# A change to a kernel

A Trainium2 kernel in raw Bass. Each change is traced through the code before it is run; then its result is given, and at the end why.

## The inputs

From the reference program:

~~~python
kernel_name = 'mk_vit_tower_d1_tok_img1024_r4_061dac'
~~~

The reference program's inputs, by name, type and shape:

~~~text
x: float32 [32, 3, 96, 96]
L0_tok_W: float32 [256, 768]
L0_tok_b: float32 [256]
L0_tok_cls_token: float32 [1, 1, 256]
L0_tok_pos_enc: float32 [1, 37, 256]
L0_attn_Wq: float32 [256, 256]
L0_attn_Wk: float32 [256, 256]
L0_attn_Wo: float32 [256, 256]
L0_attn_U_b: float32 [256, 64]
L0_attn_V_b: float32 [256, 64]
L0_attn_W_b: float32 [256, 64]
L0_attn_bias_b: float32 [256]
L0_attn_U_t: float32 [256, 64]
L0_attn_V_t: float32 [256, 64]
L0_attn_W_t: float32 [256, 64]
L0_attn_X_t: float32 [256, 64]
L0_attn_bias_t: float32 [256]
L0_attn_alpha: float32 []
L0_ffn_w_router: float32 [256, 8]
L0_ffn_b_router: float32 [8]
L0_ffn_w1: float32 [8, 256, 1024]
L0_ffn_b1: float32 [8, 1024]
L0_ffn_w2: float32 [8, 1024, 256]
L0_ffn_b2: float32 [8, 256]
~~~

## The kernel

This version passes the check below. Parts that the changes do not touch are left out, as marked.

~~~python
import concourse.bass as bass
from concourse import mybir
from contextlib import ExitStack
import numpy as np
B, CH, IMG, PATCH = 32, 3, 96, 16
NP_ = IMG // PATCH
T = NP_ * NP_ + 1
N = B * T
D = 256
KD = D // 128
R = 64
NE, F = 8, 1024
KF = F // 128
CAP = max(1, int(1.25 * N / NE))
SLOT_TILES = 2
PAIRS = KF // 2
SL = CAP + CAP % 2
# ... lines 18 to 20 left out
TT = TB * T
NT = -(-N // TT)
LAST = N - (NT - 1) * TT
KP = CH * PATCH * PATCH // 128
# ... lines 25 to 32 stand in the diff
PIECES = [(0, 1), (1, 3), (3, KP)]
SPLIT = (1, 2)
PARTED = (0,)
GROUP = GROUPS[0][1] * TT
EVEN = GROUP + GROUP % 2
# ... lines 38 to 40 left out
SC = NE * SLOT_TILES
PARTS = 3
EVEN_ROWS = 16
NOWHERE = 1000.0
# ... lines 45 to 64 stand in the diff
    whole = rows // EVEN_ROWS * EVEN_ROWS
    return [(0, whole), (whole, rows)] if whole < rows else [(0, rows)]
def blocks(a):
    return a.reshape(-1, 128, a.shape[-1]).transpose(1, 0, 2).reshape(128, -1)
def vit_block(nc, first, patches, const, vectors, attn, w1, w2, xrows, out):
# ... lines 70 to 72 left out
    with ExitStack() as ctx:
        def sb(name, shape, dt=f32):
            return ctx.enter_context(nc.sbuf_tensor(name, shape, dt))
        def sem(name):
# ... lines 77 to 88 stand in the diff
            return row.rearrange("p (a b n) -> p a b n", a=1, b=1).broadcast_to((TT, tiles, k, n))
        def spread(per_choice, tiles, n):
            return per_choice.rearrange("p t (k a) -> p t k a", a=1).broadcast_to((TT, tiles, 2, n))
# ... lines 92 to 96 left out
        b_router_s = vecs[0:TT, V_BR]
        att = sb("att", [128, A_X.stop])
        wq_s, wk_s, wo_t, v_cat, w_cat, u_cat, xt_pad = (
            wide(att[:, c]) for c in (A_WQ, A_WK, A_WO, A_V, A_W, A_U, A_X))
        first_t = sb("first_t", [128, KP, D + FIRST])
        tok_wt = first_t[:, :, 0:D]
        patch_t = sb("patch_t", [128, KP * (B * NP2 - FIRST)])
        tok_h, tok_l = (sb(n, [128, KP, D], f32r) for n in ("tok_h", "tok_l"))
# ... lines 105 to 114 stand in the diff
        h2 = sb("h2", [TT, NT, D])
        onehot = sb("onehot", [TT, NT, SL])
        rows_in = [sb(f"rows_in{q}", [ST, SLOT_TILES, D]) for q in range(2)]
# ... lines 118 to 123 left out
        m_a = sb("m_a", [128, KD, 2 * R])
        m_c = sb("m_c", [128, KD, 2 * R])
        m_h, m_l = (sb(n, [128, 3, KD, 2 * R], f32r) for n in ("m_h", "m_l"))
        uw = sb("uw", [128, D])
# ... lines 128 to 130 left out
        table = sb("table", [128, KD, T])
        wr_c = sb("wr_c", [128, KD, NE])
        mean_mat = sb("mean_mat", [128, 128])
# ... lines 134 to 140 stand in the diff
        nmr = sb("nmr", [TT, 2 * NT])
        logit = sb("logit", [TT, NT, NE])
# ... lines 143 to 148 left out
        chosen = sb("chosen", [TT, NT, NE], bf16)
        place0 = sb("place0", [TT, NT])
# ... lines 151 to 163 left out
        parts = sb("parts", [TT, NT, 2, PARTS], bf16)
# ... lines 165 to 170 left out
        coef = sb("coef", [ST, SC])
        b1_cur = [sb(f"b1_cur{q}", [128, KF]) for q in range(2)]
        b2_cur = [sb(f"b2_cur{q}", [128, KD]) for q in range(2)]
# ... lines 174 to 181 stand in the diff
        DOWN_BANKS = (4, 7)
        LAST_BANKS = (6, 5)
        const_in, attn_in, vec_in = sem("const_in"), sem("attn_in"), sem("vec_in")
        first_in = [sem(f"first_in{i}") for i in range(len(PIECES))]
        patch_in = [sem(f"patch_in{g}") for g in range(len(GROUPS))]
# ... lines 187 to 193 stand in the diff
        act_drained = sem("act_drained")
        dve_step = sem("dve_step")
        var_ready, std_ready = sem("var_ready"), sem("std_ready")
        stats1_ready, stats2_ready = sem("stats1_ready"), sem("stats2_ready")
        rows_stored = [sem(f"rows_stored{g}") for g in range(len(GROUPS))]
        out_stored = sem("out_stored")
        added = sem("added")
        out_free = sem("out_free")
        below_ready, exp_ready = sem("below_ready"), sem("exp_ready")
        coef_ready = sem("coef_ready")
        chosen_ready, weights_ready, weights_looked = sem("chosen_ready"), sem("weights_ready"), sem("weights_looked")
        w1_in = [sem(f"w1_in{q}") for q in range(2)]
        w2_in = [sem(f"w2_in{q}") for q in range(2)]
        onehot_ready, picked = sem("onehot_ready"), sem("picked")
        marks_ready, ids_looked, src_ready, dst_ready = (
            sem(n) for n in ("marks_ready", "ids_looked", "src_ready", "dst_ready"))
        gathered = [sem(f"gathered{q}") for q in range(2)]
        in_turned, buf_ready, half_ready = sem("in_turned"), sem("buf_ready"), sem("half_ready")
        up_done, hid_ready, down_done, out_t_ready = (
            sem(n) for n in ("up_done", "hid_ready", "down_done", "out_t_ready"))
        out_turned, out_s_ready = sem("out_turned"), sem("out_s_ready")
        logits_read, biases_ready = sem("logits_read"), sem("biases_ready")
# ... lines 216 to 245 stand in the diff
            a, b = PATCHES[g]
            return KP * (a * NP2 - FIRST), KP * (b * NP2 - FIRST)
        def tile_parts(a, b):
            return [(TT, a, b)] if b < NT else [(TT, a, NT - 1), (LAST, NT - 1, NT)]
        def group_cols(g):
            t0, n = GROUPS[g]
            return t0 * TT, min(N, (t0 + n) * TT)
        def group_width(g):
            c0, c1 = group_cols(g)
            return c1 - c0
# ... lines 256 to 259 left out
        def _(sp):
# ... lines 261 to 265 left out
            for g in range(1, len(GROUPS)):
                c0, c1 = patch_cols(g)
# ... lines 268 to 304 left out
        def _(pool):
            pool.memset(mean_mat[:, :], 1.0 / D).then_inc(pool_set, 1)
            pool.memset(zeros[:, :], 0.0).then_inc(pool_set, 1)
# ... lines 308 to 313 stand in the diff
                for s in range(SLOT_TILES):
                    c = e * SLOT_TILES + s
# ... lines 316 to 319 left out
            def add_out(e, q):
                if e == 0:
                    pool.wait_ge(out_stored, 16 * (len(SIZES) + len(GROUPS) * len(even_runs(TT)) + len(even_runs(LAST))))
# ... lines 323 to 343 left out
            add_out(NE - 1, (NE - 1) % 2)
        @block.scalar
# ... lines 346 to 383 stand in the diff
                    ins = copy(h2[0:LAST, NT - 1], p[0:LAST, whole * D:n * D])
                ins.then_inc(act_drained, 1)
            act.wait_ge(pool_set, 2)
            act.activation(idle[:, :], zeros[0:1, 0:1], ACT.Sqrt)
            for i, (a, b) in enumerate(PIECES):
                act.wait_ge(first_in[i], 16)
                copy(tok_h[:, a:b], tok_wt[:, a:b]).then_inc(tok_high, 1)
            def patches_high(g):
                act.wait_ge(patch_in[g], 16)
                for k in range(KP):
                    if g != SPLIT[0] and k < KP - 1:
                        act.wait_ge(patch_used, (SPLIT.index(g) - 1) * (KP - 1) + k + 1)
                    elif g != SPLIT[0]:
# ... lines 397 to 431 stand in the diff
            def hidden(e, q, pair):
                if pair == 0:
                    act.wait_ge(biases_ready, e + 1)
                act.wait_ge(up_done, e * PAIRS + pair + 1)
                for f in (2 * pair, 2 * pair + 1):
                    ins = act.activation(hid[:, f, :], bank(pair)[:, (f % 2) * SL:(f % 2 + 1) * SL], ACT.Gelu,
                                         bias=b1_cur[q][:, f:f + 1])
                ins.then_inc(hid_ready, 1)
            def weigh(e, q):
# ... lines 441 to 443 left out
                for s, size in enumerate(SIZES):
                    ins = act.activation(out_s[q][0:size, s, :], bank(6)[0:size, s * D:(s + 1) * D], ACT.Copy,
                                         scale=coef_cur[q][0:size, s:s + 1])
# ... lines 447 to 464 left out
            for s, size in enumerate(SIZES):
                act.wait_ge(out_turned, NE + s)
                act.activation(out_s[1][0:size, s, :], bank(LAST_BANKS[s])[0:size, 0:D], ACT.Copy,
# ... lines 468 to 519 stand in the diff
                dve.tensor_scalar(table[:, k, 1:T], vec_t[:, k, 1:T], vec_t[:, k, T + 1:T + 2], None, ALU.add)
            dve.tensor_tensor(table[:, :, 0:1], vec_t[:, :, 0:1], vec_t[:, :, T:T + 1], ALU.add)
            step(dve.tensor_copy(u_scale[R:, :], alpha_s[R:, :]))
            step(dve.tensor_copy(h_t[:, :, :].rearrange("p k (b t) -> p k b t", t=T)[:, :, :, 0],
                                 table[:, :, 0:1].broadcast_to((128, KD, B))))
            for i, (a, b) in enumerate(PIECES):
                dve.wait_ge(tok_high, i + 1)
                dve.tensor_tensor(tok_l[:, a:b], tok_wt[:, a:b], tok_h[:, a:b], ALU.subtract).then_inc(tok_split, 1)
            def patches_low(g):
                for k in range(KP):
                    dve.wait_ge(patch_high, SPLIT.index(g) * KP + k + 1)
                    dve.tensor_tensor(patch_l[:, k], raw_patches(g)[:, k], patch_h[:, k], ALU.subtract
                                      ).then_inc(patch_split, 1)
            def set_prefix():
                dve.wait_ge(const_in, 16)
                dve.tensor_copy(neg_prefix[:, :], cst[0:TT, C_NEG]).then_inc(prepared, 1)
            def choose(g):
                t0, n = CHOICES[g]
# ... lines 538 to 543 stand in the diff
                    ins = dve.max(top2[:, t], floored[:, t])
                step(ins)
                for t in tiles:
                    ins = dve.max_index(which[:, t], top2[:, t], floored[:, t])
                step(ins)
                step(dve.tensor_tensor(is_one[:, ts], grid(iota_slot[:, 0:NE], n, 2, NE), spread(which[:, ts, 0:2], n, NE),
                                       ALU.is_equal))
                dve.tensor_tensor(chosen[:, ts], is_one[:, ts, 0], is_one[:, ts, 1], ALU.add).then_inc(chosen_ready, 1)
            def add_up(n):
                c0, c1 = group_cols(n)
                p = filled(dve, "y", n)
                for k in range(KD):
# ... lines 556 to 608 stand in the diff
                    dve.tensor_scalar(uw[:, :], p[:, 0:D], u_scale[:, 0:1], None, ALU.mult)
# ... lines 610 to 615 stand in the diff
                    nb = b1_ - b0
                    for k in range(KD):
                        dst = h_t[:, k, b0 * T:b1_ * T].rearrange("p (b t) -> p b t", t=T)[:, :, 1:T]
# ... lines 619 to 650 stand in the diff
                dve.wait_ge(exp_ready, 1)
                dve.tensor_reduce(every[:, :], expd[:, :, 0:NE], AX.X, ALU.add)
# ... lines 653 to 742 left out
            for s, size in enumerate(SIZES):
                last_half(KD - 1, slice(s * ST, s * ST + size)).then_inc(out_t_ready, 1)
        @block.tensor
        def _(pe):
            def look_up(marks, dst):
                for t in range(NT):
                    r = rows_of(t)
                    for k in range(2):
                        ins = pe.matmul(dst, at_p[0:r, t, k, :], marks[0:r, t, k].rearrange("p c q -> p (c q)"),
                                        start=t + k == 0, stop=t == NT - 1 and k == 1)
# ... lines 753 to 780 stand in the diff
                        ins = pe.matmul(dst[:, 0:width], w[:, k, :], x[:, k, 0:width],
# ... lines 782 to 796 stand in the diff
                        for d in range(KD):
                            for k in range(KD):
# ... lines 799 to 801 left out
                elif kind == "uw":
                    pe.wait_ge(dve_step, 1)
                    pe.wait_ge(vec_in, 16)
                    pe.wait_ge(pool_set, 2)
# ... lines 806 to 813 left out
                elif kind == "proj":
                    nb = PATCHES[n][1] - PATCHES[n][0]
                    if n in SPLIT:
                        pe.wait_ge(tok_split, len(PIECES))
                        products = [(tok_h, patch_h), (tok_l, patch_h), (tok_h, patch_l)]
# ... lines 819 to 839 left out
                elif kind in ("norm1", "norm2"):
                    src = h_t if kind == "norm1" else h2_t
                    if kind == "norm1":
                        pe.wait_ge(const_in, 16)
                        pe.wait_ge(dve_step, 3)
                        drained(pe, "proj", n)
                    else:
                        drained(pe, "y", n)
                    t0, c = GROUPS[n]
                    for i in range(c):
# ... lines 850 to 853 left out
                        if kind == "norm2":
                            drained(pe, "uw", 0)
# ... lines 856 to 883 stand in the diff
                elif kind == "slots":
                    pe.wait_ge(prepared, 1)
                    t0, c = CHOICES[n]
                    own = chosen[:, t0:t0 + c].rearrange("p t e -> p (t e)")
# ... lines 888 to 906 stand in the diff
                for k in range(KD):
                    for s, size in enumerate(SIZES):
# ... lines 909 to 982 left out
        return np.concatenate([np.asarray(p) for p in parts], 1)
# ... lines 984 to 986 left out
    first = np.concatenate([a.reshape(128, KP, -1) for a in (tok_w, by_group[0])], 2).reshape(128, -1)
# ... lines 988 to 1006 left out
~~~

## The check

Each version is built for the chip and then run in the instruction-level simulator with its race detector on. The run must end, and the outputs must be finite and agree with the reference within bounds. A version can fail by a data race, a semaphore race, a deadlock, NaN or inf, wrong values, a read of memory that it has not written, or a refusal by the build. The simulator fills memory that was never written with NaN and refuses most reads of bytes that still belong to an earlier tile. The race detector takes semaphore waits and drains, with what follows from them, as order. Queue order serves between TensorE's matmuls and transposes, except in the row-tile case below; on another engine it does not order a compute instruction's write after an earlier compute instruction's read, whatever the distance. It also counts as data races, when nothing orders them, two engines on one PSUM bank and 32-partition quadrant, reads included; two matmuls from different row tiles of one tiling mode into one bank and quadrant; and two Pool instructions in which different Q7 cores both read or both write the same 16 partitions, the cores being counted from each operand's start partition. A wait on an engine's compute instruction covers its earlier compute instructions. Most reads of SBUF or PSUM bytes last written under another tensor's name are refused, padding included.

## Change 1, to the kernel above

~~~diff
--- before.py
+++ after.py
@@ -25,8 +25,7 @@
 GROUPS = [(0, 3), (3, 3), (6, 3), (9, 2)]
 KEEP_WARM = 3
 WARM_UP = 6
-CHOICES = [(0, 3), (3, 3), (6, 5)]
-MADE = [(0, 3), (3, 3), (6, 1), (7, 2), (9, 2)]
+CHOICES = [(0, 6), (6, 5)]
 PATCHES = [(t0 * TB, min(B, (t0 + n) * TB)) for t0, n in GROUPS]
 NP2 = T - 1
 FIRST = PATCHES[0][1] * NP2
@@ -45,20 +44,20 @@
 def layout(*widths):
     ends = np.cumsum(widths)
     return [slice(int(e - w), int(e)) for w, e in zip(widths, ends)]
-C_ID, C_TRI, C_NEG, C_IOTA, C_IDS, C_TRASH, C_LOW, C_EPS = layout(128, TT, TT, SL + 1, 2 * NT, SC, 1, 1)
+C_ID, C_SCALE, C_NEG, C_IOTA, C_IDS, C_TRASH, C_EPS = layout(128, T, TT, SL + 1, 2 * NT, SC, 1)
 A_WQ, A_WK, A_WO, A_V, A_W, A_U, A_X = layout(KD * D, KD * D, KD * D, *(4 * [KD * 2 * R]))
 V_VEC, V_B1, V_B2, V_WR, V_ALPHA, V_BR = layout(KD * VECS, NE * KF, NE * KD, KD * NE, 1, NE)
 def constants():
     c = np.zeros((128, C_EPS.stop), np.float32)
     c[:, C_ID] = np.eye(128)
     m, n = np.arange(TT)[:, None], np.arange(TT)[None, :]
-    c[:TT, C_TRI] = np.where((m // T == n // T) & (m <= n), 1.0 / (n % T + 1), 0.0)
+    count = np.arange(1, T + 1, dtype=np.float32)[None, :]
+    c[:, C_SCALE] = np.where(np.arange(128)[:, None] < R, 1.0 / count, 1.0 / (count * count))
     c[:TT, C_NEG] = np.where(m >= n, -1.0, 0.0)
     c[:, C_IOTA] = np.arange(SL + 1)
     p, t = np.arange(128)[:, None], np.arange(NT)[None, :]
     c[:, C_IDS] = np.stack([p + 1 + 0 * t, 0 * p + t], -1).reshape(128, -1)
     c[:, C_TRASH] = N + p + ST * (np.arange(SC)[None, :] % SLOT_TILES)
-    c[:, C_LOW] = np.arange(128)[:, None] < R
     c[:, C_EPS] = EPS
     return c
 def even_runs(rows):
@@ -77,12 +76,11 @@
             return ctx.enter_context(nc.semaphore(name))
         cst = sb("cst", [128, C_EPS.stop])
         ident = cst[:, C_ID]
-        tri = cst[0:TT, C_TRI]
+        scale = cst[:, C_SCALE]
         iota_slot = cst[0:TT, C_IOTA]
         ids = cst[0:TT, C_IDS]
         trash = cst[0:ST, C_TRASH]
         eps_col = cst[:, C_EPS]
-        low_rows = cst[:, C_LOW]
         def wide(ap, k=KD):
             return ap.rearrange("p (k n) -> p k n", k=k)
         def grid(row, tiles, k, n):
@@ -105,10 +103,10 @@
         patch_h, patch_l = (sb(n, [128, KP, FIRST], f32r) for n in ("patch_h", "patch_l"))
         h_t = sb("h_t", [128, KD, N])
         h2_t = sb("h2_t", [128, KD, N])
-        xn_t, zx_t = (sb(n, [128, KD, GROUP]) for n in ("xn_t", "zx_t"))
-        (xn_h, zx_h), (xn_l, zx_l) = (
-            [t[:, :, :].rearrange("p k n -> p (k n)")[:, m * KD * EVEN:(m + 1) * KD * EVEN].rearrange(
-                "p (k n) -> p k n", k=KD) for m in range(2)] for t in (patch_h, patch_l))
+        xn_t = [sb(f"xn_t{q}", [128, KD, GROUP]) for q in range(2)]
+        xn_h, xn_l = (t[:, :, :].rearrange("p k n -> p (k n)")[:, 0:KD * EVEN].rearrange("p (k n) -> p k n", k=KD)
+                      for t in (patch_h, patch_l))
+        same_image = sb("same_image", [128, GROUP])
         z_s = sb("z_s", [128, N])
         prod = sb("prod", [128, N])
         xn = sb("xn", [TT, NT, D])
@@ -134,7 +132,7 @@
         ones = sb("ones", [TT, TT], bf16)
         neg_prefix = sb("neg_prefix", [TT, TT], bf16)
         zeros = sb("zeros", [ST, D])
-        bn = sb("bn", [TT, 5, 6])
+        bn = sb("bn", [TT, 2 * NT, 6])
         mv = sb("mv", [TT, 2 * NT, 2])
         rstd = sb("rstd", [TT, 2 * NT])
         std = sb("std", [TT, 2 * NT])
@@ -174,8 +172,6 @@
         coef_cur = [sb(f"coef_cur{q}", [ST, SLOT_TILES]) for q in range(2)]
         idle = sb("idle", [1, 1])
         ps = ctx.enter_context(nc.psum_tensor("ps", [128, 8 * 512], f32))
-        def slot(u):
-            return ps[:, IN_SLOT[u] * 1024:(IN_SLOT[u] + 1) * 1024]
         def bank(b):
             return ps[:, b * 512:(b + 1) * 512]
         ID_BANK, WEIGHT_BANK = 5, 6
@@ -187,7 +183,8 @@
         pool_set = sem("pool_set")
         tok_high, tok_split = sem("tok_high"), sem("tok_split")
         patch_high, patch_split = sem("patch_high"), sem("patch_split")
-        m_high, zx_high = sem("m_high"), sem("zx_high")
+        m_high, m_split, xn_high = sem("m_high"), sem("m_split"), sem("xn_high")
+        z_summed, scaled, pool_step = sem("z_summed"), sem("scaled"), sem("pool_step")
         patch_used = sem("patch_used")
         psum_filled = sem("psum_filled")
         dve_drained = sem("dve_drained")
@@ -216,30 +213,52 @@
         slots_known = sem("slots_known")
         prepared = sem("prepared")
         A, B_, C, E = range(len(GROUPS))
-        UNITS = [("proj", A, "dve"), ("mac", 0, "act"), ("uw", 0, "dve"), ("proj", B_, "dve"), ("norm1", A, "act"),
-                 ("proj", C, "dve"), ("xn_t", A, "dve"), ("zx_t", A, "act"), ("norm1", B_, "act"),
-                 ("proj", E, "dve"), ("z", A, "act"), ("ac", A, "dve"), ("xn_t", B_, "dve"), ("zx_t", B_, "act"),
-                 ("norm1", C, "act"), ("y", A, "dve"), ("z", B_, "act"), ("ac", B_, "dve"),
-                 ("xn_t", C, "dve"), ("zx_t", C, "act"), ("norm1", E, "act"), ("norm2", A, "act"),
-                 ("y", B_, "dve"), ("z", C, "act"), ("ac", C, "dve"), ("xn_t", E, "dve"), ("zx_t", E, "act"),
-                 ("y", C, "dve"), ("slots", 0, "dve"), ("z", E, "act"), ("ac", E, "dve"), ("norm2", B_, "act"),
-                 ("y", E, "dve"), ("norm2", C, "act"), ("norm2", E, "act"), ("slots", 1, "dve"), ("slots", 2, "dve")]
-        UNITS = [(kind, n, "dve" if kind == "zx_t" and n in PARTED else reader) for kind, n, reader in UNITS]
+        UNITS = [("proj", A, 0), ("mac", 0, 1), ("uw", 0, 2), ("proj", B_, 3), ("norm1", A, 0), ("proj", C, 2),
+                 ("norm1", B_, 3), ("xn_t", A, 0), ("proj", E, 1), ("zc", A, 3), ("norm1", C, 2), ("norm1", E, 0),
+                 ("xn_t", B_, 1), ("a", A, 3), ("zc", B_, 1), ("y", A, 3), ("xn_t", C, 2), ("a", B_, 1),
+                 ("norm2", A, 3), ("xn_t", E, 1), ("y", B_, 2), ("zc", C, 1), ("norm2", B_, 2), ("zc", E, 1),
+                 ("a", C, 0), ("a", E, 1), ("y", C, 3), ("y", E, 1), ("norm2", C, 1), ("slots", 0, None),
+                 ("norm2", E, 0), ("slots", 1, None)]
         PLACE = {(kind, n): u for u, (kind, n, _) in enumerate(UNITS)}
-        IN_SLOT = [u % 4 for u in range(len(UNITS))]
-        PICK_SLOT = IN_SLOT[PLACE["z", E]]
-        for unit, before in ((("norm2", C), ("ac", E)), (("norm2", E), ("y", E)),
-                             (("slots", 1), ("norm2", B_)), (("slots", 2), ("norm2", B_))):
-            IN_SLOT[PLACE[unit]] = IN_SLOT[PLACE[before]]
+        PICK_SLOT, SIDE_SLOT = 3, 2
+        DVE_ORDER = [("proj", A), ("uw", 0), ("stats1", A), ("rstd1", A), ("proj", B_), ("stats1", B_), ("rstd1", B_),
+                     ("proj", C), ("xn_low", A), ("proj", E), ("sums", A), ("stats1", C), ("stats1", E), ("rstd1", C),
+                     ("prod", A), ("sums", B_), ("add_up", A), ("rstd1", E), ("prod", B_), ("stats2", A), ("rstd2", A),
+                     ("add_up", B_), ("sums", C), ("stats2", B_), ("sums", E), ("prod", C), ("rstd2", B_), ("prod", E),
+                     ("add_up", C), ("add_up", E), ("choose", 0), ("stats2", C), ("place", 0), ("stats2", E),
+                     ("rstd2", C), ("rstd2", E), ("choose", 1), ("place", 1), ("count", 0), ("count", 1)]
+        ACT_ORDER = [("mac", 0), ("root1", A), ("m_high", 0), ("norm1", A), ("root1", B_), ("xn_high", A), ("norm1", B_),
+                     ("xn_copy", B_), ("root1", C), ("norm1", C), ("root1", E), ("xn_copy", C), ("norm1", E),
+                     ("xn_copy", E), ("root2", A), ("norm2", A), ("root2", B_), ("norm2", B_), ("root2", C), ("root2", E),
+                     ("rows2", C), ("rows2", E), ("keep2", C), ("keep2", E)]
+        LAST_READ = {"proj": "proj", "uw": "uw", "zc": "sums", "a": "prod", "y": "add_up", "slots": "count",
+                     "mac": "mac", "norm1": "norm1"}
+        def last_read(kind, n):
+            if kind == "xn_t":
+                return ("xn_low", n) if n in PARTED else ("xn_copy", n)
+            if kind == "norm2":
+                return ("keep2", n) if n in (C, E) else ("norm2", n)
+            return LAST_READ[kind], n
+        READS = [last_read(kind, n) for kind, n, _ in UNITS]
+        DVE_READS = [step for step in DVE_ORDER if step in READS]
+        ACT_READS = [step for step in ACT_ORDER if step in READS]
+        def drained(eng, kind, n):
+            step = last_read(kind, n)
+            if step in DVE_READS:
+                eng.wait_ge(dve_drained, DVE_READS.index(step) + 1)
+            else:
+                eng.wait_ge(act_drained, ACT_READS.index(step) + 1)
+        def nth(order, kinds, step):
+            return [s for s in order if s[0] in kinds].index(step) + 1
+        def slot(kind, n):
+            s = UNITS[PLACE[kind, n]][2]
+            return ps[:, s * 1024:(s + 1) * 1024]
+        def slots_at(n):
+            return ps[0:TT, SIDE_SLOT * 1024 + 880 + n * 64:SIDE_SLOT * 1024 + 880 + n * 64 + CHOICES[n][1] * NE]
         pick_slot = wide(ps[:, PICK_SLOT * 1024:(PICK_SLOT + 1) * 1024])[:, :, 0:SL]
-        def drained(eng, kind, n):
-            u = PLACE[kind, n]
-            reader = UNITS[u][2]
-            eng.wait_ge(act_drained if reader == "act" else dve_drained,
-                        sum(1 for v in UNITS[:u + 1] if v[2] == reader))
         def filled(eng, kind, n):
             eng.wait_ge(psum_filled, PLACE[kind, n] + 1)
-            return slot(PLACE[kind, n])
+            return slots_at(n) if kind == "slots" else slot(kind, n)
         def rows_of(t):
             return TT if t < NT - 1 else LAST
         def patch_cols(g):
@@ -308,6 +327,28 @@
             pool.memset(u_scale[:, :], 1.0).then_inc(pool_set, 1)
             pool.memset(ones[:, :], 1.0).then_inc(pool_set, 1)
             pool.memset(logit[:, NT - 1:NT], 0.0).then_inc(pool_set, 1)
+            def by_image(ap):
+                return ap.rearrange("p (b t) -> p b t", t=T)
+            images = by_image(same_image[:, :])
+            pool.memset(images[:, :, 0:1], 0.0).then_inc(pool_set, 1)
+            pool.memset(images[:, :, 1:T], 1.0).then_inc(pool_set, 1)
+            def per_image(rows, n):
+                return scale[rows].rearrange("p (b t) -> p b t", b=1).broadcast_to((128 - R, n, T))
+            pool.wait_ge(const_in, 16)
+            pool.tensor_copy(by_image(z_s[0:R, :]), per_image(slice(0, R), B)).then_inc(pool_step, 1)
+            for m, factor in enumerate((m_a, m_c, xt_pad)):
+                pool.wait_ge(m_high, m + 1)
+                pool.tensor_tensor(m_l[:, m], factor[:, :, :], m_h[:, m], ALU.subtract).then_inc(m_split, 1)
+            pool_steps = 1
+            for n in (A, B_, C):
+                c0, c1 = group_cols(n)
+                pool.wait_ge(z_summed, nth(DVE_ORDER, ("sums",), ("sums", n)))
+                pool.tensor_tensor(by_image(z_s[R:, c0:c1]), by_image(z_s[R:, c0:c1]),
+                                   per_image(slice(R, 128), (c1 - c0) // T), ALU.mult).then_inc(pool_step, 1)
+                pool_steps += 1
+                pool.wait_ge(pool_step, pool_steps)
+                drained(pool, "zc", n)
+                pool.tensor_tensor(prod[:, c0:c1], prod[:, c0:c1], z_s[:, c0:c1], ALU.mult).then_inc(scaled, 1)
             def gather(e, q):
                 if e > SLOT_TILES:
                     pool.wait_ge(in_turned, e - 2)
@@ -346,38 +387,28 @@
         def _(act):
             def copy(dst, src):
                 return act.activation(dst, src, ACT.Copy)
-            stds = [0]
-            def take_roots(t0, t1, base):
-                stds[0] += 1
-                act.wait_ge(var_ready, stds[0])
-                for r, a, b in tile_parts(t0, t1):
+            def take_roots(kind, g):
+                base = 0 if kind == "root1" else NT
+                act.wait_ge(var_ready, nth(DVE_ORDER, ("stats1", "stats2"), ("stats1" if kind == "root1" else "stats2", g)))
+                for r, a, b in tile_parts(GROUPS[g][0], sum(GROUPS[g])):
                     ins = act.activation(std[0:r, base + a:base + b], mv[0:r, base + a:base + b, 1], ACT.Sqrt,
                                          bias=eps_col[0:r])
                 ins.then_inc(std_ready, 1)
-            def norm1(g):
-                take_roots(GROUPS[g][0], sum(GROUPS[g]), 0)
-                act.wait_ge(stats1_ready, g + 1)
-                p = slot(PLACE["norm1", g])
+            def normalise(p, g, base):
                 t0, n = GROUPS[g]
                 for i in range(n):
                     t = t0 + i
                     r = rows_of(t)
                     ins = act.activation(xn[0:r, t], p[0:r, i * D:(i + 1) * D], ACT.Identity,
-                                         bias=nmr[0:r, t:t + 1], scale=rstd[0:r, t:t + 1])
-                ins.then_inc(act_drained, 1)
-            def norm2(g):
-                if g < 3:
-                    c = CHOICES[g]
-                    take_roots(c[0], sum(c), NT)
-                    act.wait_ge(stats2_ready, g + 1)
+                                         bias=nmr[0:r, base + t:base + t + 1], scale=rstd[0:r, base + t:base + t + 1])
+                return ins
+            def rows2(g):
+                act.wait_ge(stats2_ready, nth(DVE_ORDER, ("rstd2",), ("rstd2", g)))
                 drained(act, "xn_t", g)
-                p = slot(PLACE["norm2", g])
+                normalise(slot("norm2", g), g, NT)
+            def keep2(g):
+                p = slot("norm2", g)
                 t0, n = GROUPS[g]
-                for i in range(n):
-                    t = t0 + i
-                    r = rows_of(t)
-                    act.activation(xn[0:r, t], p[0:r, i * D:(i + 1) * D], ACT.Identity,
-                                   bias=nmr[0:r, NT + t:NT + t + 1], scale=rstd[0:r, NT + t:NT + t + 1])
                 whole = n - (t0 + n == NT)
                 ins = copy(h2[:, t0:t0 + whole], p[0:TT, 0:whole * D].rearrange("p (t d) -> p t d", t=whole))
                 if whole < n:
@@ -397,35 +428,37 @@
                         act.wait_ge(psum_filled, PLACE["proj", g - 1] + 1)
                     copy(patch_h[:, k], raw_patches(g)[:, k]).then_inc(patch_high, 1)
             patches_high(SPLIT[0])
-            for kind, n, reader in UNITS:
-                if kind == "zx_t" and n in PARTED:
-                    p = filled(act, kind, n).rearrange("p (k s) -> p k s", k=KD)
-                    w = group_width(n)
-                    copy(zx_h[:, :, 0:w], p[:, :, 0:w]).then_inc(zx_high, 1)
-                if reader != "act":
-                    continue
+            for kind, n in ACT_ORDER:
                 if kind == "mac":
                     p = filled(act, kind, n)
                     copy(m_a[:, :, :], p[:, 0:256].rearrange("p (k r) -> p k r", k=KD))
                     copy(m_c[:, :, :], p[:, 256:512].rearrange("p (k r) -> p k r", k=KD)).then_inc(act_drained, 1)
                     patches_high(SPLIT[1])
                     act.wait_ge(const_in, 16)
+                elif kind in ("root1", "root2"):
+                    take_roots(kind, n)
+                elif kind == "m_high":
+                    drained(act, "mac", 0)
+                    for m, factor in enumerate((m_a, m_c, xt_pad)):
+                        copy(m_h[:, m], factor[:, :, :]).then_inc(m_high, 1)
                 elif kind == "norm1":
-                    norm1(n)
-                    if n == A:
-                        drained(act, "mac", 0)
-                        for m, factor in enumerate((m_a, m_c, xt_pad)):
-                            copy(m_h[:, m], factor[:, :, :]).then_inc(m_high, 1)
-                elif kind == "zx_t":
-                    p = filled(act, kind, n).rearrange("p (k s) -> p k s", k=KD)
+                    act.wait_ge(stats1_ready, nth(DVE_ORDER, ("rstd1",), ("rstd1", n)))
+                    normalise(slot("norm1", n), n, 0).then_inc(act_drained, 1)
+                elif kind == "xn_high":
+                    p = filled(act, "xn_t", n).rearrange("p (k s) -> p k s", k=KD)
                     w = group_width(n)
-                    copy(zx_t[:, :, 0:w], p[:, :, 0:w]).then_inc(act_drained, 1)
-                elif kind == "z":
-                    c0, c1 = group_cols(n)
-                    p = filled(act, kind, n)
-                    act.activation(z_s[:, c0:c1], p[:, 0:c1 - c0], ACT.Identity, bias=low_rows).then_inc(act_drained, 1)
+                    copy(xn_h[:, :, 0:w], p[:, :, 0:w]).then_inc(xn_high, 1)
+                elif kind == "xn_copy":
+                    p = filled(act, "xn_t", n).rearrange("p (k s) -> p k s", k=KD)
+                    w = group_width(n)
+                    copy(xn_t[n % 2][:, :, 0:w], p[:, :, 0:w]).then_inc(act_drained, 1)
                 elif kind == "norm2":
-                    norm2(n)
+                    rows2(n)
+                    keep2(n)
+                elif kind == "rows2":
+                    rows2(n)
+                elif kind == "keep2":
+                    keep2(n)
             act.wait_ge(below_ready, 1)
             act.activation(expd[:, :, :], below[:, :, :], ACT.Exp).then_inc(exp_ready, 1)
             act.activation(idle[:, :], eps_col[0:1], ACT.Gelu)
@@ -468,52 +501,41 @@
                                scale=coef_cur[1][0:size, s:s + 1]).then_inc(out_s_ready, 1)
         @block.vector
         def _(dve):
-            steps, stds = [0], [0]
+            steps = [0]
             def step(ins):
                 steps[0] += 1
                 ins.then_inc(dve_step, 1)
                 dve.wait_ge(dve_step, steps[0])
-            def read_logits(groups):
-                for g in groups:
-                    t0, c = GROUPS[g]
-                    for r, a, b in tile_parts(t0, t0 + c):
-                        raw = slot(PLACE["norm2", g])[0:r, 3 * D + (a - t0) * NE:3 * D + (b - t0) * NE]
-                        ins = dve.tensor_tensor(logit[0:r, a:b], raw.rearrange("p (t e) -> p t e", e=NE),
-                                                rstd[0:r, NT + a:NT + b].rearrange("p (t a) -> p t a", a=1
-                                                                                   ).broadcast_to((r, b - a, NE)), ALU.mult)
+            def stats(kind, g):
+                base, unit = (0, "norm1") if kind == "stats1" else (NT, "norm2")
+                t0, n = GROUPS[g]
+                p = filled(dve, unit, g)
+                for i in range(n):
+                    r = rows_of(t0 + i)
+                    ins = dve.bn_stats(bn[0:r, base + t0 + i], p[0:r, i * D:(i + 1) * D])
                 step(ins)
-                t0, t1 = GROUPS[groups[0]][0], sum(GROUPS[groups[-1]])
-                dve.tensor_tensor(logit[:, t0:t1], logit[:, t0:t1],
-                                  b_router_s.rearrange("p (a e) -> p a e", a=1).broadcast_to((TT, t1 - t0, NE)),
-                                  ALU.add).then_inc(logits_read, 1)
-            def stats(groups, base, ready, read_rest=None, meanwhile=None):
-                tiles = [(g, i) for g in groups for i in range(GROUPS[g][1])]
-                for b, (g, i) in enumerate(tiles):
-                    if i == 0:
-                        p = filled(dve, "norm2" if base else "norm1", g)
-                    r = rows_of(GROUPS[g][0] + i)
-                    ins = dve.bn_stats(bn[0:r, b], p[0:r, i * D:(i + 1) * D])
-                step(ins)
-                for b, (g, i) in enumerate(tiles):
-                    t = GROUPS[g][0] + i
-                    ins = dve.bn_aggr(mv[0:rows_of(t), base + t], bn[0:rows_of(t), b])
+                for i in range(n):
+                    ins = dve.bn_aggr(mv[0:rows_of(t0 + i), base + t0 + i], bn[0:rows_of(t0 + i), base + t0 + i])
                 ins.then_inc(var_ready, 1)
-                stds[0] += 1
-                parts = tile_parts(GROUPS[groups[0]][0], sum(GROUPS[groups[-1]]))
-                if meanwhile is not None:
-                    meanwhile()
-                dve.wait_ge(std_ready, stds[0])
+            def spread_rows(kind, g):
+                base = 0 if kind == "rstd1" else NT
+                dve.wait_ge(std_ready, nth(ACT_ORDER, ("root1", "root2"), ("root1" if kind == "rstd1" else "root2", g)))
+                parts = tile_parts(GROUPS[g][0], sum(GROUPS[g]))
                 for r, a, b in parts:
                     ins = dve.reciprocal(rstd[0:r, base + a:base + b], std[0:r, base + a:base + b])
                 step(ins)
-                if read_rest is not None:
-                    read_rest(groups)
+                if kind == "rstd2":
+                    for r, a, b in parts:
+                        raw = slot("norm2", g)[0:r, 3 * D + (a - GROUPS[g][0]) * NE:3 * D + (b - GROUPS[g][0]) * NE]
+                        dve.tensor_tensor(logit[0:r, a:b], raw.rearrange("p (t e) -> p t e", e=NE),
+                                          rstd[0:r, NT + a:NT + b].rearrange("p (t a) -> p t a", a=1
+                                                                             ).broadcast_to((r, b - a, NE)), ALU.mult)
                 for r, a, b in parts:
                     ins = dve.scalar_tensor_tensor(nmr[0:r, base + a:base + b], mv[0:r, base + a:base + b, 0], -1.0,
                                                    rstd[0:r, base + a:base + b], ALU.mult, ALU.mult)
-                ins.then_inc(ready, 1)
+                ins.then_inc(stats1_ready if kind == "rstd1" else stats2_ready, 1)
             dve.wait_ge(vec_in, 16)
-            dve.wait_ge(pool_set, 5)
+            dve.wait_ge(pool_set, 7)
             step(dve.scalar_tensor_tensor(bias_s[:, :], vec_t[:, :, T + 3], alpha_s, vec_t[:, :, T + 2],
                                           ALU.mult, ALU.add))
             for k in range(KD):
@@ -538,6 +560,9 @@
                 tiles = range(t0, t0 + n)
                 ts = slice(t0, t0 + n)
                 top1 = largest[:, ts].rearrange("p (t a) -> p t a", a=1).broadcast_to((TT, n, NE))
+                dve.wait_ge(stats2_ready, nth(DVE_ORDER, ("rstd2",), ("rstd2", (B_, E)[g])))
+                step(dve.tensor_tensor(logit[:, ts], logit[:, ts],
+                                       b_router_s.rearrange("p (a e) -> p a e", a=1).broadcast_to((TT, n, NE)), ALU.add))
                 step(dve.tensor_reduce(largest[:, ts], logit[:, ts], AX.X, ALU.max))
                 step(dve.scalar_tensor_tensor(floored[:, ts], top1, FLOOR, logit[:, ts], ALU.add, ALU.max))
                 for t in tiles:
@@ -556,53 +581,48 @@
                     ins = dve.scalar_tensor_tensor(h2_t[:, k, c0:c1], p[:, k * 512:k * 512 + c1 - c0], bias_o[:, k:k + 1],
                                                    h_t[:, k, c0:c1], ALU.add, ALU.add)
                 ins.then_inc(dve_drained, 1)
-            first_slots = iota_slot[:, 1:SL + 1].rearrange("p (a s) -> p a s", a=1)
-            def place(g, p):
+            def slots_of(g):
+                return slots_at(g).rearrange("p (t e) -> p t e", e=NE)
+            def place(g):
                 t0, n = CHOICES[g]
                 ts = slice(t0, t0 + n)
-                step(dve.scalar_tensor_tensor(place0[:, ts], p[:, :, 0], 1.0, chosen[:, ts, 0], ALU.add, ALU.mult))
-                for a, c in MADE:
-                    if t0 <= a < t0 + n:
-                        dve.tensor_tensor(onehot[:, a:a + c], first_slots.broadcast_to((TT, c, SL)),
-                                          place0[:, a:a + c].rearrange("p (t a) -> p t a", a=1).broadcast_to((TT, c, SL)),
-                                          ALU.is_equal).then_inc(onehot_ready, 1)
+                filled(dve, "slots", g)
+                step(dve.scalar_tensor_tensor(place0[:, ts], slots_of(g)[:, :, 0], 1.0, chosen[:, ts, 0], ALU.add, ALU.mult))
+                for t in range(t0, t0 + n):
+                    dve.tensor_scalar(onehot[:, t], iota_slot[:, 1:SL + 1], place0[:, t:t + 1], None, ALU.is_equal
+                                      ).then_inc(onehot_ready, 1)
+            def count(g):
+                t0, n = CHOICES[g]
+                ts = slice(t0, t0 + n)
                 dve.tensor_tensor(by_expert[:, ts], is_one[:, ts],
-                                  p.rearrange("p t (a e) -> p t a e", a=1).broadcast_to((TT, n, 2, NE)),
+                                  slots_of(g).rearrange("p t (a e) -> p t a e", a=1).broadcast_to((TT, n, 2, NE)),
                                   ALU.mult).then_inc(dve_drained, 1)
-            def know_slots(g):
                 drained(dve, "slots", g)
-                ts = slice(CHOICES[g][0], sum(CHOICES[g]))
                 dve.tensor_reduce(slot_of[:, ts], by_expert[:, ts], AX.X, ALU.add).then_inc(slots_known, 1)
                 dve.wait_ge(slots_known, g + 1)
-            def place_counts(g):
-                c = CHOICES[g][1]
-                place(g, filled(dve, "slots", g)[0:TT, 0:c * NE].rearrange("p (t e) -> p t e", e=NE))
-            for kind, n, reader in UNITS:
-                if (kind, n) == ("proj", SPLIT[0]):
-                    patches_low(SPLIT[1])
-                if kind == "norm1":
-                    stats([n], 0, stats1_ready)
-                    if n == A:
-                        for m, factor in enumerate((m_a, m_c, xt_pad)):
-                            dve.wait_ge(m_high, m + 1)
-                            dve.tensor_tensor(m_l[:, m], factor[:, :, :], m_h[:, m], ALU.subtract)
-                    continue
-                if kind == "norm2":
-                    if n < 2:
-                        stats([n], NT, stats2_ready, read_logits, (lambda: add_up(E)) if n == 1 else None)
-                    elif n == 3:
-                        stats([2, 3], NT, stats2_ready, read_logits, lambda: place_counts(1))
-                    if n != 2:
-                        dve.wait_ge(logits_read, min(n, 2) + 1)
-                        choose(min(n, 2))
-                    if n == 3:
-                        know_slots(1)
-                    continue
-                if reader != "dve":
-                    continue
-                if kind == "mac":
-                    pass
-                elif kind == "uw":
+            def running_sums(n):
+                c0, c1 = group_cols(n)
+                p = filled(dve, "zc", n)
+                w = c1 - c0
+                dve.tensor_tensor_scan(z_s[R:, c0:c1], same_image[R:, 0:w], p[R:, 0:w], 0.0, ALU.mult, ALU.add
+                                       ).then_inc(z_summed, 1)
+                dve.tensor_tensor_scan(prod[:, c0:c1], same_image[:, 0:w], p[:, 512:512 + w], 0.0, ALU.mult, ALU.add
+                                       ).then_inc(dve_drained, 1)
+            def multiply(n):
+                c0, c1 = group_cols(n)
+                if n == E:
+                    z = z_s[R:, c0:c1].rearrange("p (b t) -> p b t", t=T)
+                    dve.wait_ge(z_summed, nth(DVE_ORDER, ("sums",), ("sums", n)))
+                    step(dve.tensor_tensor(z, z, scale[R:].rearrange("p (b t) -> p b t", b=1).broadcast_to(
+                        (128 - R, (c1 - c0) // T, T)), ALU.mult))
+                    drained(dve, "zc", n)
+                    step(dve.tensor_tensor(prod[:, c0:c1], prod[:, c0:c1], z_s[:, c0:c1], ALU.mult))
+                else:
+                    dve.wait_ge(scaled, (A, B_, C).index(n) + 1)
+                p = filled(dve, "a", n)
+                dve.tensor_tensor(prod[:, c0:c1], p[:, 0:c1 - c0], prod[:, c0:c1], ALU.mult).then_inc(dve_drained, 1)
+            for kind, n in DVE_ORDER:
+                if kind == "uw":
                     set_prefix()
                     patches_low(SPLIT[0])
                     p = filled(dve, kind, n)
@@ -610,6 +630,7 @@
                     for k in range(KD):
                         dve.tensor_tensor(wr_c[:, k], wr_s[:, k], p[:, 264:264 + NE], ALU.subtract)
                     dve.tensor_copy(bias_o[:, :], p[:, 256:256 + KD]).then_inc(dve_drained, 1)
+                    patches_low(SPLIT[1])
                 elif kind == "proj":
                     p = filled(dve, kind, n)
                     b0, b1_ = PATCHES[n]
@@ -619,32 +640,27 @@
                         src = p[:, k * 512:k * 512 + nb * NP2].rearrange("p (b t) -> p b t", t=NP2)
                         ins = dve.tensor_tensor(dst, src, table[:, k:k + 1, 1:T].broadcast_to((128, nb, NP2)), ALU.add)
                     ins.then_inc(dve_drained, 1)
-                elif kind == "xn_t":
+                elif kind in ("stats1", "stats2"):
+                    stats(kind, n)
+                elif kind in ("rstd1", "rstd2"):
+                    spread_rows(kind, n)
+                elif kind == "xn_low":
                     w = group_width(n)
-                    p = filled(dve, kind, n).rearrange("p (k s) -> p k s", k=KD)[:, :, 0:w]
-                    if n in PARTED:
-                        step(dve.tensor_copy(xn_h[:, :, 0:w], p))
-                        dve.tensor_tensor(xn_l[:, :, 0:w], p, xn_h[:, :, 0:w], ALU.subtract).then_inc(dve_drained, 1)
-                    else:
-                        dve.tensor_copy(xn_t[:, :, 0:w], p).then_inc(dve_drained, 1)
-                elif kind == "zx_t":
-                    w = group_width(n)
-                    p = filled(dve, kind, n).rearrange("p (k s) -> p k s", k=KD)[:, :, 0:w]
-                    dve.wait_ge(zx_high, PARTED.index(n) + 1)
-                    dve.tensor_tensor(zx_l[:, :, 0:w], p, zx_h[:, :, 0:w], ALU.subtract).then_inc(dve_drained, 1)
-                elif kind == "ac":
-                    c0, c1 = group_cols(n)
-                    p = filled(dve, kind, n)
-                    drained(dve, "z", n)
-                    step(dve.tensor_tensor(z_s[:, c0:c1], p[:, 512:512 + c1 - c0], z_s[:, c0:c1], ALU.mult))
-                    dve.tensor_tensor(prod[:, c0:c1], p[:, 0:c1 - c0], z_s[:, c0:c1], ALU.mult).then_inc(dve_drained, 1)
-                elif kind == "y":
-                    if n != E:
-                        add_up(n)
-                elif kind == "slots":
-                    if n != 1:
-                        place_counts(n)
-                        know_slots(n)
+                    p = filled(dve, "xn_t", n).rearrange("p (k s) -> p k s", k=KD)[:, :, 0:w]
+                    dve.wait_ge(xn_high, PARTED.index(n) + 1)
+                    dve.tensor_tensor(xn_l[:, :, 0:w], p, xn_h[:, :, 0:w], ALU.subtract).then_inc(dve_drained, 1)
+                elif kind == "sums":
+                    running_sums(n)
+                elif kind == "prod":
+                    multiply(n)
+                elif kind == "add_up":
+                    add_up(n)
+                elif kind == "choose":
+                    choose(n)
+                elif kind == "place":
+                    place(n)
+                elif kind == "count":
+                    count(n)
             def per_token(c, n):
                 return c.rearrange("p (t a) -> p t a", a=1).broadcast_to((TT, NT, n))
             def weigh_tokens():
@@ -753,28 +769,27 @@
                 return ins
             def pick(g):
                 if g == 0:
-                    drained(pe, "z", E)
+                    drained(pe, "y", C)
                 t0, c = CHOICES[g]
                 for t in range(t0, t0 + c):
                     for m, (first, _n) in enumerate(GROUPS):
                         if t == first:
                             drained(pe, "norm2", m)
-                    for m, (first, _n) in enumerate(MADE):
-                        if t == first:
-                            pe.wait_ge(onehot_ready, m + 1)
+                    pe.wait_ge(onehot_ready, t + 1)
                     r = rows_of(t)
                     for k in range(KD):
                         ins = pe.matmul(pick_slot[:, k, :], xn[0:r, t, k * 128:(k + 1) * 128],
                                         onehot[0:r, t, :], start=t == 0, stop=t == NT - 1)
                 return ins
             def keep_warm(products):
-                spare = slot(PLACE["slots", 1])[:, 512:640]
+                drained(pe, "norm2", B_)
+                spare = slot("norm2", B_)[:, 0:128]
                 for _ in range(products):
                     pe.matmul(spare, mean_mat[:, :], mean_mat[:, :], start=True, stop=True)
-            def factor_product(dst, n, m, factor, src, src_h, src_l):
-                products = [(factor, src)]
+            def factor_product(dst, n, m, factor):
+                products = [(factor, xn_t[n % 2])]
                 if n in PARTED:
-                    products = [(m_h[:, m], src_h), (m_l[:, m], src_h), (m_h[:, m], src_l)]
+                    products = [(m_h[:, m], xn_h), (m_l[:, m], xn_h), (m_h[:, m], xn_l)]
                 width = EVEN if n in PARTED else group_width(n)
                 for i, (w, x) in enumerate(products):
                     for k in range(KD):
@@ -782,15 +797,15 @@
                                         start=i + k == 0, stop=i == len(products) - 1 and k == KD - 1)
                 return ins
             def claim(u):
-                before = [v for v in range(u) if IN_SLOT[v] == IN_SLOT[u]]
-                if before:
+                before = [v for v in range(u) if UNITS[v][2] == UNITS[u][2]]
+                if before and UNITS[u][2] is not None:
                     drained(pe, *UNITS[before[-1]][:2])
             pe.wait_ge(pool_set, 1)
             for _ in range(WARM_UP):
-                pe.matmul(slot(PLACE["uw", 0])[:, 0:128], mean_mat[:, :], mean_mat[:, :], start=True, stop=True)
-            for u, (kind, n, _reader) in enumerate(UNITS):
+                pe.matmul(slot("uw", 0)[:, 0:128], mean_mat[:, :], mean_mat[:, :], start=True, stop=True)
+            for u, (kind, n, _slot) in enumerate(UNITS):
                 claim(u)
-                p = slot(u)
+                p = slots_at(n) if kind == "slots" else slot(kind, n)
                 if kind == "mac":
                     pe.wait_ge(attn_in, 16)
                     for m, (w, v) in enumerate(((wq_s, v_cat), (wk_s, w_cat))):
@@ -856,28 +871,25 @@
                             for k in range(KD):
                                 ins = pe.matmul(p[0:r, 3 * D + i * NE:3 * D + (i + 1) * NE], src[:, k, cols], wr_c[:, k, :],
                                                 start=k == 0, stop=k == KD - 1)
-                elif kind in ("xn_t", "zx_t"):
+                elif kind == "xn_t":
                     drained(pe, "norm1", n)
                     t0, c = GROUPS[n]
                     for i in range(c):
                         r = rows_of(t0 + i)
                         for k in range(KD):
-                            dst = p[:, k * 512 + i * TT:k * 512 + i * TT + r]
-                            src = xn[0:r, t0 + i, k * 128:(k + 1) * 128]
-                            if kind == "xn_t":
-                                ins = pe.transpose(dst, src, ident[0:r, 0:r])
-                            else:
-                                ins = pe.matmul(dst, src, tri[0:r, 0:r], start=True, stop=True)
-                elif kind == "z":
-                    drained(pe, "zx_t", n)
-                    ins = factor_product(p[:, 0:512], n, 2, xt_pad, zx_t, zx_h, zx_l)
-                elif kind == "ac":
+                            ins = pe.transpose(p[:, k * 512 + i * TT:k * 512 + i * TT + r],
+                                               xn[0:r, t0 + i, k * 128:(k + 1) * 128], ident[0:r, 0:r])
+                elif kind == "zc":
                     drained(pe, "xn_t", n)
-                    factor_product(p[:, 0:512], n, 0, m_a, xn_t, xn_h, xn_l)
-                    ins = factor_product(p[:, 512:1024], n, 1, m_c, zx_t, zx_h, zx_l)
+                    if n in PARTED:
+                        pe.wait_ge(m_split, 3)
+                    factor_product(p[:, 0:512], n, 2, xt_pad)
+                    ins = factor_product(p[:, 512:1024], n, 1, m_c)
+                elif kind == "a":
+                    ins = factor_product(p[:, 0:512], n, 0, m_a)
                 elif kind == "y":
                     c0, c1 = group_cols(n)
-                    drained(pe, "ac", n)
+                    drained(pe, "a", n)
                     for k in range(KD):
                         ins = pe.matmul(p[:, k * 512:k * 512 + c1 - c0], uw[:, k * 128:(k + 1) * 128], prod[:, c0:c1],
                                         start=True, stop=True)
@@ -888,19 +900,16 @@
                     if n:
                         pe.wait_ge(chosen_ready, n)
                     for t in range(t0):
-                        pe.matmul(p[0:TT, 0:c * NE], ones[:, :], chosen[:, t:t + 1].broadcast_to((TT, c, NE)),
-                                  start=t == 0, stop=False)
+                        pe.matmul(p, ones[:, :], chosen[:, t:t + 1].broadcast_to((TT, c, NE)), start=t == 0, stop=False)
                     pe.wait_ge(chosen_ready, n + 1)
-                    pe.matmul(p[0:TT, 0:c * NE], neg_prefix[:, :], own, start=t0 == 0, stop=False)
+                    pe.matmul(p, neg_prefix[:, :], own, start=t0 == 0, stop=False)
                     for lag in range(c):
-                        ins = pe.matmul(p[0:TT, lag * NE:c * NE], ones[:, :], own[:, 0:(c - lag) * NE],
+                        ins = pe.matmul(p[:, lag * NE:c * NE], ones[:, :], own[:, 0:(c - lag) * NE],
                                         start=False, stop=lag == c - 1)
                 ins.then_inc(psum_filled, 1)
                 if (kind, n) == ("norm2", E):
                     pick(0)
                 if (kind, n) == ("slots", 1):
-                    pick(1)
-                if (kind, n) == ("slots", 2):
                     keep_warm(KEEP_WARM)
             def turn_in(e, q):
                 pe.wait_ge(gathered[q], 16 * (e + q))
~~~

### Trace

1. Hunks in order.
- CHOICES becomes (0,6),(6,5); MADE goes.
- Constants: C_TRI and C_LOW go, C_SCALE (T=37 columns) arrives.
- Buffers: two `xn_t`, `same_image`, a larger `bn`; `zx_*` go.
- New semaphores: `m_split`, `xn_high`, `z_summed`, `scaled`, `pool_step`.
- UNITS carries explicit PSUM slots (slot s = banks 2s, 2s+1); DVE_ORDER and ACT_ORDER arrive; `slots_at` lies inside slot 2; PICK_SLOT=3.
- Pool: `same_image`, `z_s[0:R]`, `m_l`, scaling of `z_s` and `prod`.
- ACT: roots, normalise and keep split into steps.
- DVE: stats split, scans, `multiply`, `place`, `count`.
- PE: `zc`, `a`, `pick`, `keep_warm`, `slots`.

2. Sizes. N=32·37=1184, CAP=SL=185. GROUPS covers 11 tiles, so TT=111, LAST=74, GROUP=333, EVEN=334.
Unit indices: 0 projA/0, 1 mac/1, 2 uw/2, 3 projB/3, 4 n1A/0, 5 projC/2, 6 n1B/3, 7 xtA/0, 8 projE/1, 9 zcA/3, 10 n1C/2, 11 n1E/0, 12 xtB/1, 13 aA/3, 14 zcB/1, 15 yA/3, 16 xtC/2, 17 aB/1, 18 n2A/3, 19 xtE/1, 20 yB/2, 21 zcC/1, 22 n2B/2, 23 zcE/1, 24 aC/0, 25 aE/1, 26 yC/3, 27 yE/1, 28 n2C/1, 29 slots0, 30 n2E/0, 31 slots1.

3. Are the drain counts right? DVE_READS: projA 1, uw 2, projB 3, projC 4, xn_lowA 5, projE 6, sumsA 7, prodA 8, sumsB 9, addA 10, prodB 11, addB 12, sumsC 13, sumsE 14, prodC 15, prodE 16, addC 17, addE 18, count0 19, count1 20. Each of these steps increments `dve_drained` once. ACT_READS: mac, n1A, n1B, xcB, n1C, xcC, n1E, xcE, n2A, n2B, keepC, keepE; one increment each. Counts agree.

4. Does a wait cycle exist? ACT xn_copyB needs unit 12, whose claim is projE (DVE 6); unit 10 needs projC, unit 11 needs xn_lowA, unit 9 needs n1B, earlier on ACT. ACT root1C needs stats1C, after sumsA and unit 10. root1E needs stats1E (unit 11), before rstd1C on DVE. Unit 16 needs n1C; unit 14 needs xcB; unit 17 needs sumsB; unit 15 needs prodA, which needs `scaled` 1 and unit 13. Unit 19 needs prodB and n1E (rstd1E precedes prodB). Unit 21 needs xcE and xcC. Unit 22 needs addB (unit 20, claim xcC). Unit 23 needs sumsC; 25 sumsE; 26 keep of A and prodC; 28 addE; 29 `chosen_ready` 1 from choose 0; 30 claims prodC. pick(0) needs n2A, n2B and `onehot_ready` 1..6 from place 0, which needs unit 29 only. Unit 31 needs choose 1, which needs rstd2E, root2E, stats2E (unit 30, before pick(0)). No cycle appears.

5. Double buffer `xn_t[n % 2]`: B→1, C→0, E→1. xn_copyE overwrites `xn_t[1]`, read last by unit 17 (aB). It waits `filled(act,"xn_t",E)` = unit 19, which covers 17. aC (24) reads `xn_t[0]`, not rewritten after. Closed.

6. `xn_h`/`xn_l` alias `patch_h`/`patch_l`. xn_highA waits unit 7, covering projC (5), the last SPLIT reader. Width EVEN reads column 333, written earlier by patch copies under the same tensor name, as KD·EVEN=668 lies inside KP·FIRST=6·324. ACT reads slot 0 first, DVE follows after `xn_high`. Safe.

7. Bank sharing in norm units. Tiles at columns 0..767 and logits at 768..791, banks 2s and 2s+1. In `spread_rows` the DVE logit reads precede the `nmr` instruction that increments `stats2_ready`, and `rows2` waits on it. bn_stats precede it too. So DVE and ACT are kept apart on those banks.

8. `slots_at`. Column 2048+880 = 2928, n=0 width 48, ending 2976; n=1 starts 2992, width 40. Both lie in bank 5 (2560..3071), partitions 0..110. Bank 5 is also the upper bank of slot 2, holding n2B's third tile (columns 512..767 of the slot) and logits.
Who reads bank 5 for n2B? DVE in `stats2` and `rstd2` of B, then ACT `rows2(B)` and `keep2(B)`, the last drained at `act_drained` 10.
Who writes unit 29? PE, and `claim` skips it: `if before and UNITS[u][2] is not None`. Its printed waits are `prepared` and `chosen_ready` 1. choose 0 waits `stats2_ready` for rstd2B, which comes before ACT's reads, not after.
Does PE know of ACT n2B by another path before unit 29? PE's waits on `act_drained`: unit 26 claims n2A (9); units 21, 23 wait xcE (8). Unit 28 claims yE on DVE. Through DVE: the latest wait on ACT before choose 0 is on `std_ready`, rstd2B waiting root2B, which sits before ("norm2", B_) in ACT_ORDER. rstd2C, waiting root2C, comes after choose 0 and place 0. Through Pool: it waits `m_high` only on ACT. Lines 850 to 853 are left out, but they hold the tile loop of the norm units; the first `drained(pe,"norm2",B_)` printed is in pick(0), after unit 30, and in `keep_warm`.
So the unit 29 matmuls write bank 5, quadrants 0..3, with no order against ACT's reads of bank 5 in `normalise` (i=2) and the `h2` copy. The Trainium skill, PSUM — Partial Sum Buffer, states that disjoint columns of one bank and quadrant still collide between two engines. The check counts this as a race.

9. The same gap on DVE. `place(0)` reads `slots_of(0)` in bank 5 after `filled` unit 29 only; DVE has not yet waited on root2C, so ACT's n2B reads of bank 5 are unordered against this read as well.

10. Unit 31 writes bank 5 again, while `count(0)` reads slots 0 there. PE waits `chosen_ready` 1 for the `ones` matmuls, and pick(0) waited `onehot_ready` 6, covering place 0. `count(0)` comes after `place(1)`, which waits unit 31, so it is ordered. `keep_warm` writes bank 4 after its drain. No further fault here.

11. Pool. `z_s[0:R]` is written by cores 0..3 on partitions 0..63. The scaling on `z_s[R:]` starts at partition 64; counted from the operand start, cores 0..3 touch 64..127, then `prod*z_s` reads them with cores 4..7. `pool.wait_ge(pool_step, pool_steps)` orders that pair. Next trip: the scaling for B (cores 0..3 on partitions 64..127 of `z_s`, other columns) follows the product for A with only `z_summed` between. sumsB follows prodA on DVE, which waited `scaled` 1, so ordered. sumsC follows prodB likewise. The reads of `scale[0:R]` and `scale[R:]` touch different partitions. This closes.

12. DVE scans. `tensor_tensor_scan(z_s[R:], same_image[R:], p[R:])` has one SBUF and one PSUM input, both at partition 64. `same_image` is covered by `pool_set` 7. For E, `z_s[0:R]` was written by Pool; DVE knows through `scaled`. `bn` indices are now unique per tile.

13. Values. Old form: running mean of c times (running mean of z, or 1 on low rows). New: low rows cumsum(c)/count, high rows cumsum(c)·cumsum(z)/count². These agree, given zero low columns in `xt_pad`.

14. Weighing. No deadlock and no value error were found. The fault is step 8: unit 29 writes bank 5 with no claim on n2B, while ACT's reads of that bank are unordered; step 9 repeats it between DVE and ACT. The missing order is in the semaphore graph, so the detector should report it on every schedule. A build refusal of the scan or of the Pool broadcast operands is possible but not shown. The forecast is a PSUM bank race.

Verdict before the run: it fails with a data race (chance of passing: 10 in 100).

### Result

The version failed with a data race.

~~~text
PsumBankConflict: PSUM bank conflict (core 0): PE WRITE(ps) and the earlier Activation READ(ps) both use PSUM bank 5, partitions 0-31, and nothing orders them: the earlier instruction is Activation instruction #51 and engine PE is only synchronized with Activation instructions through #47.
Prior Instruction I-377 : ACT Activation out=[dt.float32@h2_set+768:[[2816, 111], [1, 768]]] in=[dt.float32@ps_set+2048:[[4096, 111], [1, 768]], 0, 1, 0] func=ActivationFunctionType.Copy  update:S[act_drained]++1
Current Instruction I-1286 :  PE Matmult wait:S[chosen_ready]>=1 out=[dt.float32@ps_set+2928:[[4096, 111], [1, 48]]] in=[dt.bfloat16@chosen_set:[[88, 111], [1, 48]], dt.bfloat16@neg_prefix_set:[[111, 111], [1, 111]]] start_tensor_calc=True stop_tensor_calc=False tile_size=(128, 128) tile_position=(0, 0) 
~~~

## Trying a fix

Step 8 of the trace found this fault. The message's matmul at ps column 2928 is unit 29, its waits ending at `chosen_ready`; the Activation read from column 2048, ending in `act_drained`, is `keep2(B_)`. Both use bank 5. A repair can put unit 29 after `drained(pe, "norm2", B_)`.

~~~diff
--- before.py
+++ after.py
@@ -895,4 +895,5 @@
                                         start=True, stop=True)
                 elif kind == "slots":
+                    drained(pe, "norm2", B_)
                     pe.wait_ge(prepared, 1)
                     t0, c = CHOICES[n]
~~~

The wait is for `act_drained` 10, so unit 29 follows both ACT reads of bank 5, and `place(0)` follows them through `psum_filled`. ACT reaches that step needing nothing past unit 22 from PE, and `rstd2` of group B precedes `choose(0)` on DVE, so no cycle arises. Space and counts stay as they are. The remaining risk is a second fault in the left-out expert code, where `WEIGHT_BANK` 6 lies within the moved pick slot; passing is still likelier. Chance of passing: 80 in 100.

The patched version passed the check.

The run confirms that the added `drained(pe, "norm2", B_)` cures the fault; the patched version was not run on a chip. Unit 29 gives up its overlap with ACT's norm2 B. At unit 31 the wait adds no order, since `pick(0)` already made it. "Nothing past unit 22" is false: `rows2(B_)` needs `rstd2`, behind `("prod", C)` and so unit 24. Giving both slots units slot 2 in `UNITS` would not serve: `claim` would hold unit 31 for `count(0)`, which follows `place(1)` on DVE, and `place(1)` waits for unit 31. The doubt over expert code concerned left-out lines.

## Why change 1 failed

Two engines may not touch one PSUM bank and 32-partition quadrant without an order between them, disjoint columns and reads included. The check states this, and the Trainium skill, PSUM — Partial Sum Buffer, agrees. Before the change every slots unit had an entry in `IN_SLOT`, so `claim` made PE wait for that slot's last reader.

On a chip the collision occurs whenever the two accesses overlap in time (not run).

The trace in hindsight. The forecast was right, and step 8 decided it. One step is false, without effect on the verdict: step 2 gives SL as 185, but `SL = CAP + CAP % 2` rounds the odd CAP of 185 up to 186.

Step 8 assumed that the left-out lines of the norm units hold no wait on ACT's norm2 B; the message confirms this, since PE's synchronization stops short of those reads. Step 9's DVE-against-ACT race follows from the code but was not run to a report. The repair closes it too, because `place(0)` waits for unit 29, which now follows ACT's reads.

Step 13 rested on unseen contents of `xt_pad`. That doubt, the Pool ordering of step 11 and the build doubts of step 14 are settled for the check: the patched version passes, and its one added line leaves those parts alone.

To carry over. When a small matmul output is packed into spare columns of a PSUM slot and exempted from the slot's claim, compute its bank and quadrants, and confirm that its writer and its readers are ordered against the other engines' accesses to that bank in those quadrants. A wait on the signal that starts those reads does not cover them.
